# A change to a kernel

A Trainium2 kernel in Tile for eight cores. Each change is traced through the code before it is run; then its result is given, and at the end why.

## The inputs

From the reference program:

~~~python
kernel_name = 'mk_macaron_d1_jaxref_r4_7d5bcb'
_drawn_inputs = setup_float32
def setup_float32(seed: int=0):
    np.random.seed(seed)
    _w = jnp.asarray
    def _L0_attn_setup():
        import jax, jax.numpy as jnp
        import numpy as np
        LOCAL_RADIUS = 127
        TOKENS_PER_BLOCK = 16
        NEG = -1000000000.0
        def _concat_3_blocks(x):
            p = jnp.pad(x, [(0, 0), (1, 1), (0, 0), (0, 0), (0, 0)])
            return jnp.concatenate([p[:, :-2], p[:, 1:-1], p[:, 2:]], axis=2)
        def _softmax_with_extra_logit(x, axis=-1):
            m = jnp.maximum(jax.lax.stop_gradient(x.max(axis, keepdims=True)), 0)
            unnorm = jnp.exp(x - m)
            denom = unnorm.sum(axis, keepdims=True) + jnp.exp(-m)
            return unnorm / denom
        key = jax.random.key(0)
        ks = jax.random.split(key, 5)
        B, L, D, H, dh = (2, 1024, 256, 16, 64)
        return {'x': jax.random.normal(ks[0], (B, L, D), jnp.float32), 'Wq': jax.random.normal(ks[1], (D, H, dh), jnp.float32) * 0.02, 'Wk': jax.random.normal(ks[2], (D, H, dh), jnp.float32) * 0.02, 'Wv': jax.random.normal(ks[3], (D, H, dh), jnp.float32) * 0.02, 'Wo': jax.random.normal(ks[4], (H, dh, D), jnp.float32) * 0.02}
    _L0_attn_in = _L0_attn_setup()
    def _L0_ffn_setup():
        import jax, jax.numpy as jnp
        import numpy as np
        EPS = 1e-08
        def _ternary_linear(x, w):
            alpha = jnp.mean(jnp.abs(w))
            w_t = jnp.sign(w) * (jnp.abs(w) > 0.5 * alpha).astype(w.dtype)
            w_q = w + jax.lax.stop_gradient(w_t - w)
            d = x.shape[-1]
            rms = jnp.sqrt(jnp.sum(x * x, axis=-1, keepdims=True)) / jnp.sqrt(jnp.asarray(d, x.dtype))
            x_norm = x / (rms + EPS)
            return jnp.einsum('bsd,fd->bsf', x_norm, w_q)
        key = jax.random.key(0)
        k1, k2, k3 = jax.random.split(key, 3)
        d_model, d_ff = (256, 1024)
        B, S = (4, 1024)
        x = jax.random.normal(k1, (B, S, d_model), dtype=jnp.float32)
        w_up = jax.random.normal(k2, (d_ff, d_model), dtype=jnp.float32) * 0.02
        w_down = jax.random.normal(k3, (d_model, d_ff), dtype=jnp.float32) * 0.02
        return {'x': x, 'w_up': w_up, 'w_down': w_down}
    _L0_ffn_in = _L0_ffn_setup()
    _d = {'L0_attn_x': _L0_attn_in['x'], 'L0_attn_Wq': _L0_attn_in['Wq'], 'L0_attn_Wk': _L0_attn_in['Wk'], 'L0_attn_Wv': _L0_attn_in['Wv'], 'L0_attn_Wo': _L0_attn_in['Wo'], 'L0_ffn_w_up': _L0_ffn_in['w_up'], 'L0_ffn_w_down': _L0_ffn_in['w_down']}
    _x0 = _d['L0_attn_x']
    _d['L0_attn_x'] = jax.random.normal(jax.random.fold_in(jax.random.key(0), 1), (4, 2048, 256), dtype=_x0.dtype)
    del _x0
    return _d
def setup_float32(seed=0):
    import zlib
    import numpy as np
    out = dict(_drawn_inputs(seed))
    spreads = {}
    factors = {'L0_attn_Wq': 2.959, 'L0_attn_Wk': 3.139}
    for name, (base, spread) in spreads.items():
        noise = np.random.default_rng([zlib.crc32(name.encode()), seed]).standard_normal(out[name].shape)
        drawn = base * np.exp(spread * noise) if base else spread * noise
        out[name] = jnp.asarray(drawn.astype(out[name].dtype))
    for name, factor in factors.items():
        out[name] = (out[name] * factor).astype(out[name].dtype)
    return out
def setup_inputs():
    return {k: jnp.asarray(v).astype(jnp.bfloat16) for k, v in setup_float32(0).items()}
~~~

## The kernel

This version passes the check below. Lines that stand in the diff are not repeated here, as marked.

~~~python
from contextlib import ExitStack
import concourse.bass as bass
from concourse import mybir
from concourse.libnrt import PhysicalAddress, get_dma_mask_from_physical, logical_to_physical_core_id
BF = mybir.dt.bfloat16
F32 = mybir.dt.float32
ALU = mybir.AluOpType
AF = mybir.ActivationFunctionType
# ... lines 9 to 14 stand in the diff
D = 256
NB = 8
T = NB * P
H = 16
DH = 64
NP = H // 2
F = 1024
NF = F // P
HV = DH + 1
LN_EPS = 1e-5
RMS_EPS = 1e-8
ARMS = 512
NBIG = 3
NQK = 4
NPRE = 3
NWARM = 12
NPC = 4
def input_shard_spec():
    return {"L0_attn_x": (("core_a", "core_b"), "hbm", None)}
def _peer(arm, rank):
    base = arm.logical - arm.logical % 8
    phys = logical_to_physical_core_id(base + rank, arm.node_id_4 & 1)
    pa = PhysicalAddress.from_phys(phys)
    return pa, get_dma_mask_from_physical(arm.pa.phys, phys)
def _bits(mask):
    return [e for e in range(16) if mask >> e & 1]
def _mask(bits):
    return sum(1 << e for e in bits)
def kernel(tc, ins, outs):
    nc = tc.nc
    out = outs[0][:]
    x_in, wq_in, wk_in = ins["L0_attn_x"][:], ins["L0_attn_Wq"][:], ins["L0_attn_Wk"][:]
    wv_in, wo_in = ins["L0_attn_Wv"][:], ins["L0_attn_Wo"][:]
    wu_in, wd_in = ins["L0_ffn_w_up"][:], ins["L0_ffn_w_down"][:]
    V, S, G, PE, SY = nc.vector, nc.scalar, nc.gpsimd, nc.tensor, nc.sync
    with ExitStack() as es:
        sb = es.enter_context(tc.sbuf_pool(name="sb", bufs=1))
        wk2 = es.enter_context(tc.sbuf_pool(name="wk2", bufs=2))
        wk3 = es.enter_context(tc.sbuf_pool(name="wk3", bufs=6))
        psb = es.enter_context(tc.psum_pool(name="psb", bufs=NBIG))
        psm = es.enter_context(tc.psum_pool(name="psm", bufs=8 - 2 * NBIG))
        def big():
            return psb.tile([P, 2, 512], F32, name="big", tag="big")
        def mm(dt=F32):
            return psm.tile([P, 512 if dt == F32 else 1024], dt, name="mm", tag="mm")
        ld_cm = tc.sbuf_pool(name="ld", bufs=1)
        ld = ld_cm.__enter__()
        wu_raw = ld.tile([P, NF, D], BF, name="wu_raw")
        x_sb = sb.tile([P, NB, D], BF, name="x_sb")
        wd_raw = ld.tile([P, 2, F], BF, name="wd_raw")
        wq = sb.tile([P, 2, F], BF, name="wq")
        wk = sb.tile([P, 2, F], BF, name="wk")
        wv = sb.tile([P, 2, F], BF, name="wv")
        wo = sb.tile([P, NP, D], BF, name="wo")
# ... lines 69 to 77 stand in the diff
        SY.dma_start(out=wk[:], in_=wk_in.rearrange("(c p) h k -> p c (h k)", p=P))
# ... lines 79 to 84 stand in the diff
        eps = sb.tile([P, 2], F32, name="eps")
# ... lines 86 to 96 stand in the diff
        G.affine_select(out=grp[:], in_=ones_b[:, 0:8], pattern=[[-16, 8]], compare_op=ALU.is_ge, fill=0.0, base=0, channel_multiplier=1)
        G.affine_select(out=grp[:], in_=grp[:], pattern=[[16, 8]], compare_op=ALU.is_ge, fill=0.0, base=15, channel_multiplier=-1)
        par = sb.tile([P, 2], F32, name="par")
# ... lines 100 to 176 stand in the diff
                self.r2 = [None, None]
            def up(self, c, fp):
                ps = big()
                for j in range(2):
# ... lines 181 to 190 stand in the diff
            def ssq(self, c):
                ps = mm()
# ... lines 193 to 207 stand in the diff
                    i = b0 % 4 + j
# ... lines 209 to 278 stand in the diff
        vt = at.tile([P, NB + 2, H, HV], BF, name="vt")
        G.memset(vt[:, :, :, DH:HV], 1.0)
        ext = sb.tile([P, 2, 2 * P], BF, name="ext")
        qTs = [at.tile([P, T], BF, name="qT", tag=f"qT{p % NQK}") for p in range(NP)]
# ... lines 283 to 337 stand in the diff
            me = arm.logical % 8
            pa, mask = _peer(arm, me ^ 1)
            en = _bits(mask)
            cc.remote_dma_fused([
                bass.RemoteDMATransfer(dma_engine_mask=_mask(en[0:8]), srcs=[edge[:, 1 - me % 2, :, :]],
                                       dsts=[bass.Dst(rh[:], rid=pa.rid, pnc=pa.pnc, write_sem=recv.sem)], alu_op=bass.HOSTGEN_ALU_COPY),
# ... lines 344 to 368 stand in the diff
                for j in range(2):
                    PE.matmul(ss[:, j, ci * P:(ci + 1) * P], lhsT=kTs[p][j * DH:(j + 1) * DH, kb * P:(kb + 1) * P],
# ... lines 371 to 382 stand in the diff
            for i in range(2):
                b = b0 + i
                pt = pts.pop((p, b))
                for j in range(2):
                    o = (i * 2 + j) * HV
                    for ci, kb in enumerate(blks[b]):
                        PE.matmul(pv[:, o:o + HV], lhsT=pt[:, j, ci, :], rhs=vt[:, kb, 2 * p + j, :], start=ci == 0, stop=ci == 3)
            pv4 = pv[:, 0:4 * HV].rearrange("p (b j k) -> p b j k", b=2, j=2)
            rc = rec[:, p, b0:b0 + 2, :]
            V.tensor_scalar(out=rc, in0=pv4[:, :, :, DH], scalar1=1.0, scalar2=None, op0=ALU.add)
# ... lines 393 to 404 stand in the diff
                for p in range(ps0, ps1):
                    PE.matmul(pb[i // 2][:, i % 2, 0:D], lhsT=yT[:, p, b * P:(b + 1) * P], rhs=wo[:, p, :], start=p == 0, stop=p == NP - 1)
        def resid(pb, c):
            for h in range(2):
                b = 4 * c + 2 * h
# ... lines 410 to 462 stand in the diff
            for arm in tc.SwitchCoreId([POOL, SP], n=ARMS):
                me = arm.logical % 8
                if me != 0:
                    pa, mask = _peer(arm, 0)
                    cc.remote_dma(rb[:, me - 1, bs, :], ob[:, bs, :], remote_sem=cc.sems[k], pid=pa.pnc, routing_id=pa.rid, dma_engine_mask=mask)
                else:
                    SY.dma_start(out=orow[:, 0, bs, :], in_=ob[:, bs, :])
# ... lines 470 to 490 stand in the diff
~~~

## The check

Each version is built for the chip and then run in the instruction-level simulator with its race detector on. The run must end, and the outputs must be finite and agree with the reference within bounds. A version can fail by a data race, a semaphore race, a deadlock, NaN or inf, wrong values, a read of memory that it has not written, or a refusal by the build. The simulator fills memory that was never written with NaN and refuses most reads of bytes that still belong to an earlier tile. Tile gives a tile its slot at its first write; tiles of one tag take their slots in the order in which the code first writes them, while other ready work may be reordered; a deadlock over slots is found when the kernel is built. The race detector takes semaphore waits and drains, with what follows from them, as order. Queue order serves between TensorE's matmuls and transposes, except in the row-tile case below; on another engine it does not order a compute instruction's write after an earlier compute instruction's read, whatever the distance. It also counts as data races, when nothing orders them, two engines on one PSUM bank and 32-partition quadrant, reads included; two matmuls from different row tiles of one tiling mode into one bank and quadrant; and two Pool instructions in which different Q7 cores both read or both write the same 16 partitions, the cores being counted from each operand's start partition. A wait on an engine's compute instruction covers its earlier compute instructions. Most reads of SBUF or PSUM bytes last written under another tensor's name are refused, padding included.

## Change 1, to the kernel above

~~~diff
--- before.py
+++ after.py
@@ -9,6 +9,8 @@
 POOL = mybir.EngineType.Pool
 SP = mybir.EngineType.SP
 PEE = mybir.EngineType.PE
+ACT = mybir.EngineType.Activation
+DVE = mybir.EngineType.DVE
 I32 = mybir.dt.int32
 GROUPS = [list(range(8))]
 P = 128
@@ -69,9 +71,9 @@
         xr = x_in.flatten_outer_dims().rearrange("(n p) d -> p n d", p=P)
         wur = wu_in.rearrange("(c p) d -> p c d", p=P)
         SY.dma_start(out=x_sb[:, 0:4, :], in_=xr[:, 0:4, :])
+        SY.dma_start(out=x_sb[:, 4:8, :], in_=xr[:, 4:8, :])
         SY.dma_start(out=wu_raw[:, 0:4, :], in_=wur[:, 0:4, :])
         SY.dma_start(out=wu_raw[:, 4:8, :], in_=wur[:, 4:8, :])
-        SY.dma_start(out=x_sb[:, 4:8, :], in_=xr[:, 4:8, :])
         SY.dma_start(out=wd_raw[:], in_=wd_in.rearrange("(c p) f -> p c f", p=P))
         SY.dma_start(out=wv[:], in_=wv_in.rearrange("(c p) h k -> p c (h k)", p=P))
         SY.dma_start(out=wq[:], in_=wq_in.rearrange("(c p) h k -> p c (h k)", p=P))
@@ -79,6 +81,8 @@
         SY.dma_start(out=wo[:], in_=wo_in.rearrange("(c h) k d -> (h k) c d", h=2))
         ones_b = sb.tile([P, P], BF, name="ones_b")
         V.memset(ones_b[:], 1.0)
+        zero = sb.tile([P, 512], BF, name="zero")
+        V.memset(zero[:], 0.0)
         pw = sb.tile([P, 12], F32, name="pw")
         V.memset(pw[:, 0:8], 0.5)
         V.memset(pw[:, 8:12], -0.5)
@@ -86,11 +90,8 @@
         V.memset(eps[:, 0:1], 0.0)
         V.memset(eps[:, 1:2], LN_EPS)
         warm = sb.tile([P, 1], F32, name="warm")
-        S.activation(out=warm[:], in_=pw[:, 0:1], func=AF.Sqrt)
         ones_f = sb.tile([P, P], F32, name="ones_f")
         V.memset(ones_f[:], 0.5 / (F * D))
-        zero = sb.tile([P, 512], BF, name="zero")
-        V.memset(zero[:], 0.0)
         ident = sb.tile([P, P], BF, name="ident")
         G.affine_select(out=ident[:], in_=ones_b[:], pattern=[[-1, P]], compare_op=ALU.is_equal, fill=0.0, base=0, channel_multiplier=1)
         grp = sb.tile([P, 8], BF, name="grp")
@@ -100,77 +101,54 @@
         for arm in tc.SwitchCoreId([POOL], n=ARMS):
             G.memset(par[:, 0:1], float(arm.logical % 2))
             G.memset(par[:, 1:2], float(1 - arm.logical % 2))
-        masks = sb.tile([P, 3, 2, P], BF, name="masks")
-        G.affine_select(out=masks[:, 0, 0, :], in_=ones_b[:], pattern=[[-1, P]], compare_op=ALU.is_gt, fill=0.0, base=0, channel_multiplier=1)
-        G.affine_select(out=masks[:, 0, 1, :], in_=ones_b[:], pattern=[[1, P]], compare_op=ALU.is_gt, fill=0.0, base=0, channel_multiplier=-1)
-        G.tensor_copy(out=masks[:, 1, :, :], in_=masks[:, 0, :, :])
-        G.tensor_copy(out=masks[:, 2, :, :], in_=masks[:, 0, :, :])
-        G.tensor_scalar(out=masks[:, 1, 0, :], in0=masks[:, 0, 0, :], scalar1=par[:, 0:1], scalar2=None, op0=ALU.mult)
-        G.tensor_scalar(out=masks[:, 2, 1, :], in0=masks[:, 0, 1, :], scalar1=par[:, 1:2], scalar2=None, op0=ALU.mult)
         rb = sb.tile([P, 7, NB, D], BF, name="rb")
-        order = es.enter_context(tc.manual_schedule(engines={PEE}))
+        es.enter_context(tc.manual_schedule(engines={PEE, ACT, DVE}))
         hot = psb.tile([P, 512], F32, name="hot", tag="big")
         def warmup(n):
             for _ in range(n):
                 PE.matmul(hot[:], lhsT=zero[:, 0:P], rhs=zero[:], start=True, stop=True)
-        warmup(NWARM)
-        wuT = sb.tile([P, 2, F], BF, name="wuT")
-        wdT = sb.tile([P, NF, D], BF, name="wdT")
-        junk = ld.tile([P, 2048], BF, name="junk")
-        def abs_sum(raw, ws, i, n):
-            flat = raw[:].rearrange("p a b -> p (a b)")
-            S.activation(out=junk[:, 0:n], in_=flat[:, i * n:(i + 1) * n], func=AF.Abs, accum_out=ws[:, i:i + 1])
-        def threshold(ws, tname):
-            ps = mm()
-            k = ws.shape[-1]
-            for i in range(k):
-                PE.matmul(ps[:, 0:1], lhsT=ones_f[:], rhs=ws[:, i:i + 1], start=i == 0, stop=i == k - 1)
-            th = sb.tile([P, 2], F32, name="th_" + tname)
-            V.tensor_copy(out=th[:, 0:1], in_=ps[:, 0:1])
-            V.tensor_scalar(out=th[:, 1:2], in0=ps[:, 0:1], scalar1=-1.0, scalar2=None, op0=ALU.mult)
-            return th
-        def ternary(raw, dst, th):
-            n = raw.shape[-1]
-            high = wk3.tile([P, n], BF, name="high", tag=f"high{n}", bufs=2)
-            low = wk3.tile([P, n], BF, name="low", tag=f"low{n}", bufs=2)
-            V.tensor_scalar(out=high[:], in0=raw, scalar1=th[:, 0:1], scalar2=None, op0=ALU.is_gt)
-            V.tensor_scalar(out=low[:], in0=raw, scalar1=th[:, 1:2], scalar2=None, op0=ALU.is_lt)
-            V.tensor_tensor(out=dst, in0=high[:], in1=low[:], op=ALU.subtract)
-        def ln_norm(src, c, mode, xn, act_sqrt=False):
-            st = wk2.tile([P, 4, 6], F32, name="bst", tag="bst")
-            mv = wk2.tile([P, 4, 2], F32, name="bmv", tag="bmv")
-            r = wk2.tile([P, 4, 4], F32, name="brs", tag="brs")
-            for i in range(4):
-                V.bn_stats(out=st[:, i, :], in_=src[:, 4 * c + i, :])
-            for i in range(4):
-                V.bn_aggr(out=mv[:, i, :], in_=st[:, i, :])
-            if act_sqrt:
+        class Norm:
+            def __init__(self, src, c, xn):
+                self.src, self.c, self.xn = src, c, xn
+                self.st = wk2.tile([P, 4, 6], F32, name="bst", tag="bst")
+                self.mv = wk2.tile([P, 4, 2], F32, name="bmv", tag="bmv")
+                self.r = wk2.tile([P, 4, 4], F32, name="brs", tag="brs")
+            def stats(self, i0, i1):
+                for i in range(i0, i1):
+                    V.bn_stats(out=self.st[:, i, :], in_=self.src[:, 4 * self.c + i, :])
+            def aggr(self, i0=0, i1=4):
+                for i in range(i0, i1):
+                    V.bn_aggr(out=self.mv[:, i, :], in_=self.st[:, i, :])
+            def act_roots(self):
                 for k in range(2):
-                    S.activation(out=r[:, k, :], in_=mv[:, :, 1], func=AF.Sqrt, bias=eps[:, k:k + 1])
+                    S.activation(out=self.r[:, k, :], in_=self.mv[:, :, 1], func=AF.Sqrt, bias=eps[:, k:k + 1])
+            def pool_roots(self):
+                r = self.r
+                V.tensor_scalar(out=r[:, 1, :], in0=self.mv[:, :, 1], scalar1=LN_EPS, scalar2=None, op0=ALU.add)
+                V.tensor_copy(out=r[:, 0, :], in_=self.mv[:, :, 1])
+                G.tensor_tensor(out=r[:, 0:2, :], in0=r[:, 0:2, :], in1=pw[:, 0:8].rearrange("p (a b) -> p a b", a=2), op=ALU.pow)
+            def ffn_scale(self):
+                r = self.r
                 V.scalar_tensor_tensor(out=r[:, 2, :], in0=r[:, 1, :], scalar=RMS_EPS, in1=r[:, 0, :], op0=ALU.mult, op1=ALU.add)
                 V.reciprocal(out=r[:, 3, :], in_=r[:, 2, :])
-            elif mode == "ffn":
-                V.tensor_scalar(out=r[:, 1, :], in0=mv[:, :, 1], scalar1=LN_EPS, scalar2=None, op0=ALU.add)
-                V.tensor_copy(out=r[:, 0, :], in_=mv[:, :, 1])
-                G.tensor_tensor(out=r[:, 0:2, :], in0=r[:, 0:2, :], in1=pw[:, 0:8].rearrange("p (a b) -> p a b", a=2), op=ALU.pow)
-                V.scalar_tensor_tensor(out=r[:, 2, :], in0=r[:, 1, :], scalar=RMS_EPS, in1=r[:, 0, :], op0=ALU.mult, op1=ALU.add)
-                V.reciprocal(out=r[:, 3, :], in_=r[:, 2, :])
-            else:
-                V.tensor_scalar(out=r[:, 1, :], in0=mv[:, :, 1], scalar1=LN_EPS, scalar2=None, op0=ALU.add)
-                G.tensor_tensor(out=r[:, 3, :], in0=r[:, 1, :], in1=pw[:, 8:12], op=ALU.pow)
-            for i in range(4):
-                V.tensor_scalar(out=xn[:, i, :], in0=src[:, 4 * c + i, :], scalar1=mv[:, i, 0:1], scalar2=r[:, 3, i:i + 1], op0=ALU.subtract, op1=ALU.mult)
-        def ln_T(xn, dstT, c, e0, e1):
+            def ln_scale(self):
+                V.tensor_scalar(out=self.r[:, 1, :], in0=self.mv[:, :, 1], scalar1=LN_EPS, scalar2=None, op0=ALU.add)
+                G.tensor_tensor(out=self.r[:, 3, :], in0=self.r[:, 1, :], in1=pw[:, 8:12], op=ALU.pow)
+            def apply(self, blocks, eng=None):
+                for i in blocks:
+                    (eng or V).tensor_scalar(out=self.xn[:, i, :], in0=self.src[:, 4 * self.c + i, :], scalar1=self.mv[:, i, 0:1], scalar2=self.r[:, 3, i:i + 1], op0=ALU.subtract, op1=ALU.mult)
+        def norm_T(xn):
             ps = mm(BF)
-            for i in range(4):
-                for d in range(2):
+            for d in range(2):
+                for i in range(4):
                     PE.transpose(ps[:, d * 512 + i * P: d * 512 + (i + 1) * P], xn[:, i, d * P:(d + 1) * P], ident[:])
-            dst, src = dstT[:, :, c * 512:(c + 1) * 512], ps[:].rearrange("p (d t) -> p d t", d=2)
-            e0(out=dst[:, 0, :], in_=src[:, 0, :])
-            e1(out=dst[:, 1, :], in_=src[:, 1, :])
+            return ps
+        def norm_evac(ps, dstT, c, e0, e1):
+            for d, e in enumerate((e0, e1)):
+                e(out=dstT[:, d, c * 512:(c + 1) * 512], in_=ps[:, d * 512:(d + 1) * 512])
+        VC, SC = V.tensor_copy, S.copy
         class Ffn:
-            def __init__(self, pool, src, xT, dst, act_sq):
-                self.act_sq = act_sq
+            def __init__(self, pool, src, xT, dst):
                 self.src, self.xT, self.dst = src, xT, dst
                 self.hT = [pool.tile([P, NF, 512], BF, name=f"hT{c}") for c in range(2)]
                 self.h2 = [pool.tile([P, NF, 512], BF, name=f"h2{c}") for c in range(2)]
@@ -181,10 +159,12 @@
                     f = 2 * fp + j
                     for d in range(2):
                         PE.matmul(ps[:, j, :], lhsT=wuT[:, d, f * P:(f + 1) * P], rhs=self.xT[:, d, c * 512:(c + 1) * 512], start=d == 0, stop=d == 1)
-                h = self.hT[c][:, 2 * fp:2 * fp + 2, :]
-                S.activation(out=h, in_=ps[:], func=AF.Gelu)
-                h2 = self.h2[c][:, 2 * fp:2 * fp + 2, :]
-                if self.act_sq(c, fp):
+                return ps
+            def gelu(self, c, fp, ps):
+                S.activation(out=self.hT[c][:, 2 * fp:2 * fp + 2, :], in_=ps[:], func=AF.Gelu)
+            def sq(self, c, fp, act=False):
+                h, h2 = self.hT[c][:, 2 * fp:2 * fp + 2, :], self.h2[c][:, 2 * fp:2 * fp + 2, :]
+                if act:
                     S.activation(out=h2, in_=h, func=AF.Square)
                 else:
                     V.tensor_tensor(out=h2, in0=h, in1=h, op=ALU.mult)
@@ -193,15 +173,16 @@
                 for i in range(4):
                     for f in range(NF):
                         PE.matmul(ps[:, i:i + 1], lhsT=self.h2[c][:, f, i * P:(i + 1) * P], rhs=ones_b[:, 0:1], start=f == 0, stop=f == NF - 1)
-                r2 = wk2.tile([P, 2, 4], F32, name="r2", tag="r2")
+                return ps
+            def r2a(self, c, ps):
+                r2 = self.r2[c] = wk2.tile([P, 2, 4], F32, name="r2", tag="r2")
                 V.tensor_scalar(out=r2[:, 0, :], in0=ps[:, 0:4], scalar1=4.0 / F, scalar2=None, op0=ALU.mult)
                 G.tensor_tensor(out=r2[:, 0, :], in0=r2[:, 0, :], in1=pw[:, 0:4], op=ALU.pow)
+            def r2b(self, c):
+                r2 = self.r2[c]
                 V.tensor_scalar(out=r2[:, 0, :], in0=r2[:, 0, :], scalar1=2 * RMS_EPS, scalar2=None, op0=ALU.add)
                 V.reciprocal(out=r2[:, 1, :], in_=r2[:, 0, :])
-                self.r2[c] = r2
             def down(self, b0):
-                self.down_out(b0, self.down_mm(b0))
-            def down_mm(self, b0):
                 c = b0 // 4
                 ps = big()
                 for j in range(2):
@@ -209,70 +190,162 @@
                     for f in range(NF):
                         PE.matmul(ps[:, j, 0:D], lhsT=self.hT[c][:, f, i * P:(i + 1) * P], rhs=wdT[:, f, :], start=f == 0, stop=f == NF - 1)
                 return ps
-            def down_out(self, b0, ps):
+            def out(self, b0, ps):
                 c = b0 // 4
                 for j in range(2):
                     i = b0 % 4 + j
                     V.scalar_tensor_tensor(out=self.dst[:, b0 + j, :], in0=ps[:, j, 0:D], scalar=self.r2[c][:, 1, i:i + 1], in1=self.src[:, b0 + j, :], op0=ALU.mult, op1=ALU.add)
-        x1 = sb.tile([P, NB, D], F32, name="x1")
-        xnT = wk2.tile([P, 2, T], BF, name="xnT", tag="xT")
-        xn = wk2.tile([P, NB, D], BF, name="xn", tag="xn")
+        wuT = sb.tile([P, 2, F], BF, name="wuT")
+        wdT = sb.tile([P, NF, D], BF, name="wdT")
+        junk = ld.tile([P, 1024], BF, name="junk")
         tu = ld.tile([P, NF, D], BF, name="tu")
         td = ld.tile([P, 2, F], BF, name="td")
         ws_u = sb.tile([P, 2], F32, name="ws_u")
-        ws_d = sb.tile([P, 1], F32, name="ws_d")
-        abs_sum(wu_raw, ws_u, 0, 1024)
-        ln_norm(x_sb, 0, "ffn", xn[:, 0:4, :], act_sqrt=True)
-        abs_sum(wu_raw, ws_u, 1, 1024)
-        th_u = threshold(ws_u, "u")
-        f1 = Ffn(ld, x_sb, xnT, x1, lambda c, fp: c == 0 and fp < 2)
+        ws_d = sb.tile([P, 2], F32, name="ws_d")
+        x1 = sb.tile([P, NB, D], F32, name="x1")
+        x2 = sb.tile([P, NB, D], F32, name="x2")
+        xnT = wk2.tile([P, 2, T], BF, name="xnT", tag="xT")
+        xn = wk2.tile([P, NB, D], BF, name="xn", tag="xn")
+        def abs_sum(raw, ws, i):
+            flat = raw[:].rearrange("p a b -> p (a b)")
+            S.activation(out=junk[:], in_=flat[:, i * 1024:(i + 1) * 1024], func=AF.Abs, accum_out=ws[:, i:i + 1])
+        def threshold_mm(ws):
+            ps = mm()
+            for i in range(2):
+                PE.matmul(ps[:, 0:1], lhsT=ones_f[:], rhs=ws[:, i:i + 1], start=i == 0, stop=i == 1)
+            return ps
+        def threshold(ps, tname):
+            th = sb.tile([P, 2], F32, name="th_" + tname)
+            V.tensor_copy(out=th[:, 0:1], in_=ps[:, 0:1])
+            V.tensor_scalar(out=th[:, 1:2], in0=ps[:, 0:1], scalar1=-1.0, scalar2=None, op0=ALU.mult)
+            return th
+        def compare(raw, th):
+            n = raw.shape[-1]
+            high = wk3.tile([P, n], BF, name="high", tag=f"high{n}", bufs=2)
+            low = wk3.tile([P, n], BF, name="low", tag=f"low{n}", bufs=2)
+            V.tensor_scalar(out=high[:], in0=raw, scalar1=th[:, 0:1], scalar2=None, op0=ALU.is_gt)
+            V.tensor_scalar(out=low[:], in0=raw, scalar1=th[:, 1:2], scalar2=None, op0=ALU.is_lt)
+            return high, low
+        def combine(dst, hl):
+            V.tensor_tensor(out=dst, in0=hl[0][:], in1=hl[1][:], op=ALU.subtract)
+        def wu_slice(t, q):
+            return t[:, 2 * q:2 * q + 2, :].rearrange("p a b -> p (a b)")
         def wu_T(q):
-            ternary(wu_raw[:, 2 * q:2 * q + 2, :].rearrange("p a b -> p (a b)"), tu[:, 2 * q:2 * q + 2, :].rearrange("p a b -> p (a b)"), th_u)
             ps = mm(BF)
             for d in range(2):
                 for i in range(2):
                     PE.transpose(ps[:, d * 256 + i * P:d * 256 + (i + 1) * P], tu[:, 2 * q + i, d * P:(d + 1) * P], ident[:])
-            S.copy(out=wuT[:, :, 256 * q:256 * q + 256], in_=ps[:, 0:512].rearrange("p (d f) -> p d f", d=2))
+            return ps
+        def wu_evac(q, ps, eng):
+            eng(out=wuT[:, :, 256 * q:256 * q + 256], in_=ps[:, 0:512].rearrange("p (d f) -> p d f", d=2))
         def wd_T(q, eng):
             ps = mm(BF)
             for f in range(4):
                 for d in range(2):
                     PE.transpose(ps[:, f * D + d * P:f * D + (d + 1) * P], td[:, d, (4 * q + f) * P:(4 * q + f + 1) * P], ident[:])
             eng(out=wdT[:, 4 * q:4 * q + 4, :], in_=ps[:].rearrange("p (f d) -> p f d", f=4))
-        ln_T(xn[:, 0:4, :], xnT, 0, V.tensor_copy, S.copy)
+        f1 = Ffn(ld, x_sb, xnT, x1)
+        S.activation(out=warm[:], in_=pw[:, 0:1], func=AF.Sqrt)
+        warmup(NWARM)
+        n0, n1 = Norm(x_sb, 0, xn[:, 0:4, :]), Norm(x_sb, 1, xn[:, 4:8, :])
+        n0.stats(0, 4)
+        n0.aggr()
+        n0.act_roots()
+        abs_sum(wu_raw, ws_u, 0)
+        n1.stats(0, 2)
+        n0.ffn_scale()
+        n0.apply((2, 3), G)
+        n0.apply((0, 1))
+        n1.stats(2, 4)
+        n1.aggr()
+        abs_sum(wu_raw, ws_u, 1)
+        n1.act_roots()
+        pt0 = norm_T(n0.xn)
+        pth = threshold_mm(ws_u)
+        th_u = threshold(pth, "u")
+        norm_evac(pt0, xnT, 0, SC, SC)
         warmup(2)
-        wu_T(0)
-        warmup(1)
-        wu_T(1)
-        f1.up(0, 0)
-        ln_norm(x_sb, 1, "ffn", xn[:, 4:8, :], act_sqrt=True)
-        abs_sum(wd_raw, ws_d, 0, 2048)
-        wu_T(2)
-        f1.up(0, 1)
-        wu_T(3)
-        f1.up(0, 2)
-        th_d = threshold(ws_d, "d")
+        hl = compare(wu_slice(wu_raw, 0), th_u)
+        combine(wu_slice(tu, 0), hl)
+        pq = wu_T(0)
+        wu_evac(0, pq, SC)
+        S.activation(out=warm[:], in_=n1.r[:, 1, 0:1], func=AF.Gelu)
+        hl = compare(wu_slice(wu_raw, 1), th_u)
+        combine(wu_slice(tu, 1), hl)
+        pq1 = wu_T(1)
+        u = f1.up(0, 0)
+        hl = compare(wu_slice(wu_raw, 2), th_u)
+        wu_evac(1, pq1, VC)
+        combine(wu_slice(tu, 2), hl)
+        pq2 = wu_T(2)
+        f1.gelu(0, 0, u)
+        u = f1.up(0, 1)
+        abs_sum(wd_raw, ws_d, 0)
+        hl = compare(wu_slice(wu_raw, 3), th_u)
+        wu_evac(2, pq2, VC)
+        combine(wu_slice(tu, 3), hl)
+        pq3 = wu_T(3)
+        f1.gelu(0, 1, u)
+        u = f1.up(0, 2)
+        abs_sum(wd_raw, ws_d, 1)
+        n1.ffn_scale()
+        n1.apply((2, 3), G)
+        n1.apply((0, 1))
+        wu_evac(3, pq3, VC)
+        f1.gelu(0, 2, u)
+        u = f1.up(0, 3)
+        f1.gelu(0, 3, u)
+        pt1 = norm_T(n1.xn)
+        pth = threshold_mm(ws_d)
+        norm_evac(pt1, xnT, 1, VC, VC)
+        th_d = threshold(pth, "d")
+        hls = [compare(wd_raw[:, d, :], th_d) for d in range(2)]
         for d in range(2):
-            ternary(wd_raw[:, d, :], td[:, d, :], th_d)
-        f1.up(0, 3)
-        ln_T(xn[:, 4:8, :], xnT, 1, V.tensor_copy, V.tensor_copy)
-        f1.up(1, 0)
-        f1.up(1, 1)
-        wd_T(0, S.copy)
-        wd_T(1, V.tensor_copy)
-        f1.up(1, 2)
-        f1.up(1, 3)
+            combine(td[:, d, :], hls[d])
+        for fp in range(2):
+            u = f1.up(1, fp)
+            f1.gelu(1, fp, u)
+        f1.sq(0, 0, act=True)
+        wd_T(0, VC)
+        wd_T(1, SC)
+        for fp in range(2, 4):
+            u = f1.up(1, fp)
+            f1.gelu(1, fp, u)
+        f1.sq(0, 1)
+        f1.sq(0, 2)
+        f1.sq(0, 3)
         xa = wk2.tile([P, NB, D], BF, name="xa", tag="xn")
         xaT = wk2.tile([P, 2, T], BF, name="xaT", tag="xT")
-        f1.ssq(0)
-        f1.down(0)
-        f1.down(2)
-        ln_norm(x1, 0, "ln", xa[:, 0:4, :])
-        late = f1.down_mm(4)
-        f1.ssq(1)
-        f1.down_out(4, late)
-        f1.down(6)
-        ln_norm(x1, 1, "ln", xa[:, 4:8, :])
+        n0, n1 = Norm(x1, 0, xa[:, 0:4, :]), Norm(x1, 1, xa[:, 4:8, :])
+        d0 = f1.down(0)
+        q0 = f1.ssq(0)
+        f1.r2a(0, q0)
+        f1.sq(1, 0)
+        f1.sq(1, 1)
+        f1.r2b(0)
+        f1.out(0, d0)
+        d2 = f1.down(2)
+        n0.stats(0, 2)
+        f1.out(2, d2)
+        n0.stats(2, 4)
+        n0.aggr()
+        n0.ln_scale()
+        d4 = f1.down(4)
+        f1.sq(1, 2)
+        f1.sq(1, 3)
+        q1 = f1.ssq(1)
+        n0.apply(range(4))
+        f1.r2a(1, q1)
+        d6 = f1.down(6)
+        f1.r2b(1)
+        f1.out(4, d4)
+        n1.stats(0, 2)
+        f1.out(6, d6)
+        n1.stats(2, 4)
+        n1.aggr()
+        n1.ln_scale()
+        n1.apply(range(4))
+        S.activation(out=warm[:], in_=x1[:, 7, 0:1], func=AF.Exp, scale=0.0)
         ld_cm.__exit__(None, None, None)
         at_cm = tc.sbuf_pool(name="at", bufs=1, reuse_waits="tile")
         at = at_cm.__enter__()
@@ -283,55 +356,55 @@
         kTs = [at.tile([P, T + 2 * P], BF, name="kT", tag=f"kT{p % NQK}") for p in range(NP)]
         def tokens(d, b):
             return xaT[:, d, b * P:(b + 1) * P] if b < NB else ext[:, d, (b - NB) * P:(b - NB + 1) * P]
-        def vproj(b):
+        def vproj(b, eng=None):
             ps = big()
             for hh in range(2):
                 for d in range(2):
                     PE.matmul(ps[:, hh, :], lhsT=tokens(d, b), rhs=wv[:, d, hh * 512:(hh + 1) * 512], start=d == 0, stop=d == 1)
-            S.copy(out=vt[:, b, :, 0:DH], in_=ps[:].rearrange("p a (h k) -> p (a h) k", h=8))
+            (eng or SC)(out=vt[:, b, :, 0:DH], in_=ps[:].rearrange("p a (h k) -> p (a h) k", h=8))
         def vproj_half(b, hh):
             ps = mm()
             for d in range(2):
                 PE.matmul(ps[:], lhsT=tokens(d, b), rhs=wv[:, d, hh * 512:(hh + 1) * 512], start=d == 0, stop=d == 1)
-            V.tensor_copy(out=vt[:, b, hh * 8:(hh + 1) * 8, 0:DH], in_=ps[:].rearrange("p (h k) -> p h k", h=8))
-        def qkproj(p, c, which, ps=None, eng=None):
+            VC(out=vt[:, b, hh * 8:(hh + 1) * 8, 0:DH], in_=ps[:].rearrange("p (h k) -> p h k", h=8))
+        def qkproj(p, c, which):
             w, dst = ((wq, qTs[p]), (wk, kTs[p]))[which]
-            ps = mm()[:] if ps is None else ps
-            eng = eng or V.tensor_copy
+            ps = mm()
             if c < 2:
                 for d in range(2):
-                    PE.matmul(ps, lhsT=w[:, d, p * P:(p + 1) * P], rhs=xaT[:, d, c * 512:(c + 1) * 512], start=d == 0, stop=d == 1)
-                eng(out=dst[:, c * 512:(c + 1) * 512], in_=ps)
+                    PE.matmul(ps[:], lhsT=w[:, d, p * P:(p + 1) * P], rhs=xaT[:, d, c * 512:(c + 1) * 512], start=d == 0, stop=d == 1)
+                VC(out=dst[:, c * 512:(c + 1) * 512], in_=ps[:])
             else:
                 for d in range(2):
                     PE.matmul(ps[:, 0:2 * P], lhsT=wk[:, d, p * P:(p + 1) * P], rhs=ext[:, d, :], start=d == 0, stop=d == 1)
-                eng(out=dst[:, T:T + 2 * P], in_=ps[:, 0:2 * P])
+                VC(out=dst[:, T:T + 2 * P], in_=ps[:, 0:2 * P])
         def qk_wide(p, c):
             ps = big()
             for which, w in enumerate((wq, wk)):
                 for d in range(2):
                     PE.matmul(ps[:, which, :], lhsT=w[:, d, p * P:(p + 1) * P], rhs=xaT[:, d, c * 512:(c + 1) * 512], start=d == 0, stop=d == 1)
-            V.tensor_copy(out=qTs[p][:, c * 512:(c + 1) * 512], in_=ps[:, 0, :])
-            S.copy(out=kTs[p][:, c * 512:(c + 1) * 512], in_=ps[:, 1, :])
+            VC(out=qTs[p][:, c * 512:(c + 1) * 512], in_=ps[:, 0, :])
+            SC(out=kTs[p][:, c * 512:(c + 1) * 512], in_=ps[:, 1, :])
         edge = sb.tile([P, 2, 2, P], BF, name="edge")
         gown = sb.tile([P, 2, 64], BF, name="gown")
         rh = sb.tile([P, 2, P], BF, name="rh")
         rg = sb.tile([P, 2, 64], BF, name="rg")
-        psg = [None]
-        def sums(c):
+        def sums(psg, c):
             for b in range(4 * c, 4 * c + 4):
                 for d in range(2):
-                    PE.matmul(psg[0][:, d * 64 + b * 8: d * 64 + b * 8 + 8], lhsT=xa[:, b, d * P:(d + 1) * P], rhs=grp[:], start=True, stop=True)
-        ln_T(xa[:, 0:4, :], xaT, 0, S.copy, S.copy)
+                    PE.matmul(psg[:, d * 64 + b * 8: d * 64 + b * 8 + 8], lhsT=xa[:, b, d * P:(d + 1) * P], rhs=grp[:], start=True, stop=True)
+        pt = norm_T(n0.xn)
+        norm_evac(pt, xaT, 0, SC, SC)
         G.tensor_copy(out=edge[:, 0, :, :], in_=xaT[:, :, 0:P])
-        psg[0] = mm()
-        sums(0)
+        psg = mm()
+        sums(psg, 0)
         for b in range(4):
             vproj(b)
-        ln_T(xa[:, 4:8, :], xaT, 1, V.tensor_copy, S.copy)
+        pt = norm_T(n1.xn)
+        norm_evac(pt, xaT, 1, VC, SC)
         G.tensor_copy(out=edge[:, 1, :, :], in_=xaT[:, :, T - P:T])
-        sums(1)
-        V.tensor_copy(out=gown[:], in_=psg[0][:, 0:128].rearrange("p (d g) -> p d g", d=2))
+        sums(psg, 1)
+        VC(out=gown[:], in_=psg[:, 0:128].rearrange("p (d g) -> p d g", d=2))
         cc = es.enter_context(tc.collective(replica_groups=GROUPS, shared_outs=[rh[:], rg[:], rb[:]], sems=NPC + 1))
         recv = cc.sems[NPC]
         for arm in tc.SwitchCoreId([POOL], n=ARMS):
@@ -344,25 +417,26 @@
                 bass.RemoteDMATransfer(dma_engine_mask=_mask(en[8:16]), srcs=[gown[:]],
                                        dsts=[bass.Dst(rg[:], rid=pa.rid, pnc=pa.pnc, write_sem=recv.sem)], alu_op=bass.HOSTGEN_ALU_COPY),
             ])
-        for p in range(NPRE):
+        for p in range(2):
             for c in range(2):
                 qk_wide(p, c)
         cc.wait_inc(recv, 16, acquire=[rh[:], rg[:]])
-        V.tensor_copy(out=ext[:, :, 0:P], in_=rh[:])
-        V.tensor_copy(out=ext[:, :, P:P + 64], in_=gown[:])
-        V.tensor_copy(out=ext[:, :, P + 64:2 * P], in_=rg[:])
-        S.activation(out=warm[:], in_=pw[:, 0:1], func=AF.Exp)
+        VC(out=ext[:, :, 0:P], in_=rh[:])
+        VC(out=ext[:, :, P:P + 64], in_=gown[:])
+        VC(out=ext[:, :, P + 64:2 * P], in_=rg[:])
+        for p in range(2, NPRE):
+            for c in range(2):
+                qk_wide(p, c)
         for p in range(NPRE):
             qkproj(p, 2, 1)
-        for b in (8, 9, 4):
-            vproj(b)
+        vproj(8)
+        vproj(9)
+        vproj(4)
         yns = [at.tile([P, NB, P], BF, name="yn", tag=f"yn{p % 2}") for p in range(NP)]
         yT = at.tile([P, NP, T], BF, name="yT")
         rec = sb.tile([P, NP, NB, 2], F32, name="rec")
         blks = [[b - 1 if b > 0 else NB, b + 1 if b < NB - 1 else NB, b, NB + 1] for b in range(NB)]
         pts = {}
-        def variant(b):
-            return 1 if b == 0 else (2 if b == NB - 1 else 0)
         def scores(p, b):
             ss = big()
             for ci, kb in enumerate(blks[b]):
@@ -371,12 +445,11 @@
                               rhs=qTs[p][j * DH:(j + 1) * DH, b * P:(b + 1) * P], start=True, stop=True)
             pt = wk3.tile([P, 2, 4, P], BF, name="pt", tag="pt")
             S.activation(out=pt[:].rearrange("p j c q -> p j (c q)"), in_=ss[:], func=AF.Exp, scale=0.125)
-            if 0 < b < NB - 1:
-                G.affine_select(out=pt[:, :, 0, :], in_=pt[:, :, 0, :], pattern=[[0, 2], [-1, P]], compare_op=ALU.is_gt, fill=0.0, base=0, channel_multiplier=1)
-                G.affine_select(out=pt[:, :, 1, :], in_=pt[:, :, 1, :], pattern=[[0, 2], [1, P]], compare_op=ALU.is_gt, fill=0.0, base=0, channel_multiplier=-1)
-            else:
-                V.tensor_tensor(out=pt[:, :, 0:2, :].rearrange("p j c q -> p j (c q)"), in0=pt[:, :, 0:2, :].rearrange("p j c q -> p j (c q)"),
-                                in1=masks[:, variant(b), :, :].rearrange("p c q -> p (c q)").unsqueeze(1).to_broadcast([P, 2, 2 * P]), op=ALU.mult)
+            G.affine_select(out=pt[:, :, 0, :], in_=pt[:, :, 0, :], pattern=[[0, 2], [-1, P]], compare_op=ALU.is_gt, fill=0.0, base=0, channel_multiplier=1)
+            G.affine_select(out=pt[:, :, 1, :], in_=pt[:, :, 1, :], pattern=[[0, 2], [1, P]], compare_op=ALU.is_gt, fill=0.0, base=0, channel_multiplier=-1)
+            if b in (0, NB - 1):
+                e = 0 if b == 0 else 1
+                G.tensor_scalar(out=pt[:, :, e, :], in0=pt[:, :, e, :], scalar1=par[:, e:e + 1], scalar2=None, op0=ALU.mult)
             pts[p, b] = pt
         def weigh(p, b0):
             pv = mm()
@@ -393,12 +466,11 @@
             V.reciprocal(out=rc, in_=rc)
             V.tensor_tensor(out=yns[p][:, b0:b0 + 2, :].rearrange("p b (j k) -> p b j k", j=2), in0=pv4[:, :, :, 0:DH],
                             in1=rc.unsqueeze(3).to_broadcast([P, 2, 2, DH]), op=ALU.mult)
-        def ytrans(p, c0, n, eng=None):
+        def ytrans(p, c0, n, eng):
             ps = mm(BF)
             for i in range(n):
                 PE.transpose(ps[:, i * P:(i + 1) * P], yns[p][:, c0 + i, :], ident[:])
-            (eng or V.tensor_copy)(out=yT[:, p, c0 * P:(c0 + n) * P], in_=ps[:, 0:n * P])
-        x2 = sb.tile([P, NB, D], F32, name="x2")
+            eng(out=yT[:, p, c0 * P:(c0 + n) * P], in_=ps[:, 0:n * P])
         def wo_part(pb, c, ps0, ps1):
             for i in range(4):
                 b = 4 * c + i
@@ -410,53 +482,52 @@
                 V.tensor_tensor(out=x2[:, b:b + 2, :], in0=pb[h][:, :, 0:D], in1=x1[:, b:b + 2, :], op=ALU.add)
         xf = wk2.tile([P, NB, D], BF, name="xf", tag="xn")
         xfT = wk2.tile([P, 2, T], BF, name="xfT", tag="xT")
+        n0, n1 = Norm(x2, 0, xf[:, 0:4, :]), Norm(x2, 1, xf[:, 4:8, :])
         steps = [(p, b) for p in range(NP) for b in range(0, NB, 2)]
         fill = {n: [] for n in range(len(steps))}
-        for n, vbs in enumerate(((5,), (6,), (7,))):
-            for vb in vbs:
-                for hh in range(2):
-                    fill[n].append(lambda vb=vb, hh=hh: vproj_half(vb, hh))
+        for n, vb in enumerate((5, 6, 7)):
+            for hh in range(2):
+                fill[n].append(lambda vb=vb, hh=hh: vproj_half(vb, hh))
+        n = 4
+        for p in range(NPRE, NP):
+            for c, w in ((0, 0), (0, 1), (2, 1), (1, 1), (1, 0)):
+                fill[n].append(lambda p=p, c=c, w=w: qkproj(p, c, w))
+                if c != 2 or n < 12:
+                    n += 1
         for p in range(NP - 1):
-            fill[4 * p + 6].append(lambda p=p: ytrans(p, 0, NB))
-        n = 5
-        for p in range(NPRE, NP):
-            for c, w in ((0, 0), (0, 1), (1, 1), (1, 0)):
-                if n in (14, 22):
-                    n += 1
-                fill[n].append(lambda p=p, c=c, w=w: qkproj(p, c, w))
-                if (c, w) == (0, 1):
-                    fill[n].append(lambda p=p: qkproj(p, 2, 1))
-                n += 1
+            fill[4 * p + 6].append(lambda p=p: ytrans(p, 0, NB, VC))
         for i in range(2):
             scores(0, i)
         for n, (p, b) in enumerate(steps):
             if n + 1 < len(steps):
                 for i in range(2):
                     scores(steps[n + 1][0], steps[n + 1][1] + i)
-            k = b // 2
             for task in fill[n][0:1]:
                 task()
-            if p == NP - 1 and k == 3:
-                po = [big(), big()]
-                wo_part(po, 0, 0, NP - 1)
+            if n == len(steps) - 1:
+                po0 = [big(), big()]
+                wo_part(po0, 0, 0, NP - 1)
             if n > 0:
                 weigh(*steps[n - 1])
             for task in fill[n][1:]:
                 task()
-        ytrans(NP - 1, 0, 4, S.copy)
+        ytrans(NP - 1, 0, 4, SC)
         weigh(*steps[-1])
-        wo_part(po, 0, NP - 1, NP)
-        resid(po, 0)
-        ln_norm(x2, 0, "ffn", xf[:, 0:4, :], act_sqrt=True)
-        po = [big(), big()]
-        wo_part(po, 1, 0, NP - 1)
-        ytrans(NP - 1, 4, 4, S.copy)
-        wo_part(po, 1, NP - 1, NP)
-        resid(po, 1)
+        wo_part(po0, 0, NP - 1, NP)
+        resid(po0, 0)
+        n0.stats(0, 4)
+        n0.aggr()
+        n0.act_roots()
+        n0.ffn_scale()
+        n0.apply(range(4))
+        po1 = [big(), big()]
+        wo_part(po1, 1, 0, NP - 1)
+        ytrans(NP - 1, 4, 4, SC)
+        wo_part(po1, 1, NP - 1, NP)
         at_cm.__exit__(None, None, None)
         hp = es.enter_context(tc.sbuf_pool(name="hp", bufs=1, reuse_waits="tile"))
         ob = x_sb
-        f2 = Ffn(hp, x2, xfT, ob, lambda c, fp: c == 0 and fp % 2 == 0)
+        f2 = Ffn(hp, x2, xfT, ob)
         need = sum(len(_bits(get_dma_mask_from_physical(logical_to_physical_core_id(r, 0), logical_to_physical_core_id(0, 0)))) for r in range(1, 8))
         orow = out.flatten_outer_dims().rearrange("(r n p) d -> p r n d", p=P, n=NB)
         def emit_out(k, bs):
@@ -470,21 +541,46 @@
                     cc.wait_inc(cc.sems[k], need, acquire=[rb[:, :, bs, :]])
                     for i in range(bs.start, bs.stop):
                         SY.dma_start(out=orow[:, 1:8, i, :], in_=rb[:, :, i, :])
-        ln_T(xf[:, 0:4, :], xfT, 0, S.copy, S.copy)
+        resid(po1, 1)
+        n1.stats(0, 4)
+        n1.aggr()
+        n1.pool_roots()
+        pt = norm_T(n0.xn)
+        norm_evac(pt, xfT, 0, SC, SC)
+        us = [f2.up(0, 0), f2.up(0, 1)]
+        f2.gelu(0, 0, us[0])
+        f2.gelu(0, 1, us[1])
+        f2.sq(0, 0, act=True)
+        f2.sq(0, 1)
+        n1.ffn_scale()
+        n1.apply(range(4))
+        for fp in (2, 3):
+            u = f2.up(0, fp)
+            f2.gelu(0, fp, u)
+        f2.sq(0, 2)
+        f2.sq(0, 3)
+        d0 = f2.down(0)
+        q0 = f2.ssq(0)
+        pt = norm_T(n1.xn)
+        norm_evac(pt, xfT, 1, VC, SC)
+        f2.r2a(0, q0)
         for fp in range(4):
-            f2.up(0, fp)
-        ln_norm(x2, 1, "ffn", xf[:, 4:8, :])
-        early = f2.down_mm(0)
-        f2.ssq(0)
-        f2.down_out(0, early)
-        emit_out(0, slice(0, 2))
-        ln_T(xf[:, 4:8, :], xfT, 1, V.tensor_copy, S.copy)
-        for fp in range(4):
-            f2.up(1, fp)
-        f2.down(2)
+            u = f2.up(1, fp)
+            f2.gelu(1, fp, u)
+            if fp == 0:
+                f2.r2b(0)
+                f2.out(0, d0)
+                emit_out(0, slice(0, 2))
+            f2.sq(1, fp)
+        d2 = f2.down(2)
+        f2.out(2, d2)
         emit_out(1, slice(2, 4))
-        f2.ssq(1)
-        f2.down(4)
+        d4 = f2.down(4)
+        q1 = f2.ssq(1)
+        f2.r2a(1, q1)
+        d6 = f2.down(6)
+        f2.r2b(1)
+        f2.out(4, d4)
         emit_out(2, slice(4, 6))
-        f2.down(6)
+        f2.out(6, d6)
         emit_out(3, slice(6, 8))
~~~

### Trace

1. Hunks in order.
   - Engine constants `ACT` and `DVE` are added. The second `x_sb` load moves earlier on SP. `zero` and its memset move up, and the Sqrt `warm` moves down.
   - `masks` is removed. `manual_schedule` grows from `{PEE}` to `{PEE, ACT, DVE}`.
   - `ln_norm`, `ln_T` and `ternary` are split into `Norm`, `norm_T`/`norm_evac` and `compare`/`combine`. `Ffn` is split into `up`, `gelu`, `sq`, `ssq`, `r2a`, `r2b`, `down` and `out`.
   - `junk` shrinks to 1024 and `ws_d` becomes `[P, 2]`. The first FFN is written out by hand.
   - `qk_wide` for p=2 moves behind the halo wait. Edge masks go to Pool with `par`. The fill table is renumbered, and the tail is written out by hand.

2. `order` disappears. Every remaining line of the kernel is either in the listing or in a hunk, and none names `order`. The name is therefore safe to drop.

3. With three engines held to code order, can a slot wait for a release written later? This needs at most 2 live `mm` tiles and 3 live `big` tiles at each point of the code.
   - `mm`, first FFN: `pt0` and `pth` make 2. `threshold` frees `pth` and `norm_evac(pt0...)` frees `pt0` before `pq = wu_T(0)`.
   - `pq` is evacuated before `pq1`; `wu_evac(1, pq1, VC)` comes before `pq2 = wu_T(2)`; `wu_evac(2...)` before `pq3`; `wu_evac(3...)` before `pt1`. Then `pt1` and the second `pth` make 2, both read before `wd_T(0, VC)`.
   - `q0` and `q1` are each read by `r2a` before another `mm()`. At the halo, `psg` lives across the second `norm_T`: 2.
   - In the tail, `q0` and `pt` make 2, and `norm_evac` and `r2a(0, q0)` follow with no third tile. The count holds.

4. `big`, 3 slots of 2 banks.
   - `hot` ends at `warmup(2)`, before the first `up`. Each `u` is read by its `gelu` before the next `up`.
   - First FFN downs: d0 is out before d2, and d2 is out before d4. d4 and d6 make 2.
   - Tail: `po0` takes two slots at n=31, when no further `scores` are issued. `resid(po0, 0)` precedes `po1`, and `resid(po1, 1)` precedes `us`, which takes 2. In the second FFN, d0 plus one `u` make 2, and d4 and d6 make 2.
   - The maximum stays within 3, so code order always reaches the releases.

5. SBUF tags with 2 bufs: does the third `Norm` reuse anything still live?
   - Each of `bst`, `bmv` and `brs` sees six tiles, first written in the order n0, n1, n0', n1', n0'', n1''. The last readers of the first pair are `n1.apply((2, 3), G)`, `n1.apply((0, 1))` and the Gelu warm on `n1.r[:, 1, 0:1]`, all before n0'.stats.
   - `n0''` and `n1''` are constructed before attention but first written after it.
   - `high1024` and `low1024` hold two pairs in `hls`, with bufs 2, and both are combined next. `r2` has four tiles, the first two finished before `f2`. Nothing overlaps.

6. Is each value written before it is read?
   - `act_roots` writes `r` rows 0 and 1; `ffn_scale` writes rows 2 and 3; `apply` reads row 3. `pool_roots` followed by `ffn_scale` matches the old "ffn" branch, and `ln_scale` matches the old else branch.
   - `sq` covers fp 0..3 for c=0 before `ssq(0)`, and 0,1 then 2,3 for c=1 before `ssq(1)`. In `f2` all four of each chunk precede its `ssq`. All eight `gelu` calls are present in each FFN.
   - `up(0, fp)` needs `wuT` columns 256·fp on; the evacuation of q = fp is written ahead each time. `wdT` halves are both written before `down(0)`.
   - The Exp warm reads `x1[:, 7, 0:1]`, written by `f1.out(6, d6)`; scale 0.0 gives exp(0), finite.

7. Threshold of `w_down`: two halves of 1024 cover the 2048 elements per partition, and `threshold_mm` sums both columns with start at i=0 and stop at i=1. The value equals the old single column.

8. Pool operands: `apply(..., G)` reads `x_sb`, `mv` and `r` and writes `xn`, all in SBUF. Its two pointer scalars are both F32. Pool touches no PSUM here. All operands start at partition 0, so each core keeps its own 16 partitions. The split of `xn` between Pool and DVE is by block, on disjoint bytes.

9. Edge masks: both `affine_select` calls now run for every b, with the same predicates that built `masks`. For b=0, e=0 multiplies by `par[:, 0:1]`; for b=7, e=1 multiplies by `par[:, 1:2]`. The old variants 1 and 2 scaled the same column by the same scalar. The in-place `G.tensor_scalar` follows the selects as a tracked dependency on `pt`.

10. Fill table, run by hand.
   - p=3: n=4..8; `scores(3,0)` is issued at n=11.
   - p=4: 9, 10, 11, 12, 13; scores at n=15. The qT0 slot's last reader, `scores(0,7)`, is at n=2.
   - p=5: 14, 15, 16, 16, 17; scores at 19. p=6: 18 to 21; scores at 23. p=7: 22 to 25; scores at 27.
   - `ytrans(p)` at 4p+6 follows `weigh(p, 6)` at 4p+4 and precedes `weigh(p+2, 0)` at 4p+9, which takes the same `yn` slot. Largest key is 30.
   - vt blocks 5, 6, 7 are written at n=0, 1, 2; `weigh(0, 4)` at n=3 is the first to need 5 and 6. Every producer leads.

11. Two engines on one bank: `norm_evac(pt, xaT, 1, VC, SC)` has DVE and ACT read one 2 KiB tile. The Trainium skill says such reads collide when simultaneous. Within one tensor Tile serializes a same-bank pair from two engines, so a semaphore separates them. `qk_wide` reads two different banks.

12. Halo: could DVE, now in order, block what peers wait for? The sends need `edge` and `gown`, both complete before the DVE copies from `rh`. The p=2 projections follow the wait and feed no send. No cross-core cycle appears. `emit_out(1)` still precedes the Pool `pow` of c=1, and peers' sends need nothing from core 0's output stage.

13. Pool lifetimes: `ytrans(NP - 1, 4, 4, SC)` and the last `wo_part` precede `at_cm.__exit__`; `resid(po1, 1)` after it touches PSUM, `x1` and `x2` only. Space shrinks by `masks` (1536 bytes) and half of `junk` (2048 bytes); `x2` is the same 8 KiB tile in the same pool.

14. Weighing: no fault was found. The riskiest new thing is fixed order on three engines with two `mm` slots, closed by evacuations such as `wu_evac(1, pq1, VC)` being written before the next allocation. The second is the Pool edge mask, closed by its equality with the old mask product. The forecast is a pass.

Verdict before the run: it passes the check (chance of passing: 84 in 100).

### Result

The version passed the check.

## Why change 1 passed

A near version read memory that it had not written, or went out of bounds:

~~~text
concourse.bass_interp.WorkerFailure: Worker process crashed during simulation: 1 (exit code 1), 2 (exit code 1), 3 (exit code 1), 4 (exit code 1), 5 (exit code 1), 6 (exit code 1), 7 (exit code 1), 8 (exit code 1)
Worker 1 raised RuntimeError: Attempt to read data for sbuf tensor kT_1623 (id: 84) accessed memory that's potentially conflicting with
- kT_1619 (line 356, id: 80)
(The other workers' errors are in this exception's `raised`, and on stderr.)
~~~

From that version to this one:

~~~diff
--- before.py
+++ after.py
@@ -492,6 +492,4 @@
         for p in range(NPRE, NP):
             for c, w in ((0, 0), (0, 1), (2, 1), (1, 1), (1, 0)):
-                if n % 4 == 2 and n > 12:
-                    n += 1
                 fill[n].append(lambda p=p, c=c, w=w: qkproj(p, c, w))
                 if c != 2 or n < 12:
~~~

What broke in the near version is the order between `qkproj` and `scores` in attention. PE issues in code order under `manual_schedule`. Iteration n issues the scores of step n + 1 before it runs `fill[n]`, so every first-half projection of pair p, and the projection of its external key columns, must sit before n = 4p - 1.

In the passing table, `qkproj(6, 0, 0)` falls at 18, `(6, 0, 1)` at 19, and `(6, 2, 1)` and `(6, 1, 1)` at 20. `scores(6, 0)` is issued at 23. For pairs 5 and 7 the external key columns are written at 16 and 24, and their scores start at 19 and 27.

The near version also had `if n % 4 == 2 and n > 12: n += 1`. It pushes `qkproj(6, 0, 1)` to 21 and `qkproj(6, 2, 1)` to 23, after the scores of iteration 23. For block 0, `blks` puts `NB` first, so the first matmul reads columns of `kTs[6]` that nothing has yet written under that name. Their last writer is `kTs[2]`, under the same tag because `tag=f"kT{p % NQK}"` with `NQK = 4`. The message's ids 84 and 80, also four apart, fit. It does not give p, but the table does: only pairs 6 and 7 have key columns written too late, and the scores of pair 6 are issued first, at 23 against 27. The rule is the checker's: most reads of bytes last written under another tensor's name are refused, this one among them.

On a chip. No chip run of this version is shown, and a pass in the simulator leaves that open.

The trace in hindsight. The forecast was right. Step 10 decided it: it runs the fill table and sets each pair's writes against the iteration of its first scores, 11, 15, 19, 23 and 27. Recounted, its keys hold: 14, 15, 16, 16, 17 for pair 5, 18 to 21 for pair 6, 22 to 25 for pair 7, and 30 as the largest key. The result settles the doubts of steps 3 and 4 over slots under three fixed engines, of step 11 over shared banks, and of step 12 over the halo, for this version under the checker. Step 14 ranked the slots and the edge mask as riskiest rather than the fill order, where the near version broke.

To carry over. When projections are spread over loop iterations and share rotating tags, tabulate each write's iteration against the first read, counting that scores for the next step are issued before the iteration's own fill tasks. Include the external key columns, which the first score block reads first.
